# A change to a kernel

A Trainium2 kernel in raw Bass. Each change is traced through the code before it is run; then its result is given, and at the end why.

## The inputs

From the reference program:

~~~python
kernel_name = 'mk_gnn_preln_d4_gnn_r64_4bbb54'
~~~

The reference program's inputs, by name, type and shape:

~~~text
x: float32 [100000, 16]
src: int32 [50000]
dst: int32 [50000]
edge_attr_16: float32 [50000, 16]
edge_type_8: int32 [50000]
edge_type_90: int32 [50000]
edge_weight: float32 [50000]
L0_gnn_W1: float32 [16, 96]
L0_gnn_a_src1: float32 [3, 32]
L0_gnn_a_dst1: float32 [3, 32]
L0_gnn_b1: float32 [96]
L0_gnn_W2: float32 [96, 32]
L0_gnn_a_src2: float32 [1, 32]
L0_gnn_a_dst2: float32 [1, 32]
L0_gnn_b2: float32 [32]
L0_gnn_Wf: float32 [32, 16]
L0_gnn_bf: float32 [16]
L1_gnn_W1: float32 [8, 16, 32]
L1_gnn_root1: float32 [16, 32]
L1_gnn_b1: float32 [32]
L1_gnn_W2: float32 [8, 32, 16]
L1_gnn_root2: float32 [32, 16]
L1_gnn_b2: float32 [16]
L3_gnn_Ws: float32 [16, 16]
L3_gnn_Wa: float32 [1, 48]
L3_gnn_weight: float32 [30, 16, 16]
L3_gnn_w_comp: float32 [90, 30]
~~~

## The kernel

This version passes the check below. Parts that the changes do not touch are left out, as marked.

~~~python
from contextlib import ExitStack
import concourse.bass as bass
from concourse import mybir
ALU = mybir.AluOpType
ACT = mybir.ActivationFunctionType
F32 = mybir.dt.float32
F16 = mybir.dt.float16
I32 = mybir.dt.int32
U32 = mybir.dt.uint32
AX_X = mybir.AxisListType.X
P = 128
FEAT = 16
HEADS1, CH = 3, 32
HID = HEADS1 * CH
NREL, RELS, BASES = 8, 90, 30
C = 800
# ... lines 17 to 32 left out
        self.engine, self.sem, self.n = engine, sem, 0
# ... lines 34 to 37 left out
def hold(engine, sem, value):
    engine.wait_ge(sem, value)
    engine.nop(nofuse=True)
BATCH = 8
def paced(engine, landing, s, first=0):
# ... lines 43 to 53 left out
def gnn_kernel(nc, x, src, dst, edge_attr_16, edge_type_8, edge_type_90, edge_weight,
# ... lines 55 to 91 left out
    with ExitStack() as top:
# ... lines 93 to 98 left out
        before = sb("before", [P, P])
# ... lines 100 to 104 left out
        w1_dense = sb("w1_dense", [P, 8, HID])
# ... lines 106 to 120 left out
        earlier = sb("earlier", [P, 4, P], ctx=sorting)
# ... lines 122 to 131 left out
        with ExitStack() as ctx:
            def tmp(name, shape, dt=F32):
                return sb(name, shape, dt, ctx)
# ... lines 135 to 184 left out
            with nc.Block() as block:
# ... lines 186 to 255 left out
                def _(dve):
# ... lines 257 to 290 left out
                    v.tensor_tensor(w1_dense[:], bcast(w1_rep[:].unsqueeze(1), [P, 8, HID]),
# ... lines 292 to 332 left out
                    for k in range(3):
                        col = 1664 + FEAT * k
                        nc.tensor.matmul(ps[:, col:col + FEAT], wa_wide[:, k], ws_sb[:], start=True, stop=True)
                    nc.tensor.matmul(ps[0:RELS, 2048:2048 + FEAT * FEAT], comp_t[:],
                                     basis[:].rearrange("b i o -> b (i o)"), start=True, stop=True).then_inc(s_prods, 1)
                @block.scalar
                def _(act):
                    MANY = EP // 16 * 16
                    assert EREST % 8 == 0
                    act.wait_ge(s_cleared, 1)
                    for to, frm, landed in ((edge_i[:, 1], dst, s_edges), (edge_i[:, 0], src, s_edges),
                                            (edge_i[:, 2], edge_type_8, s_edges), (edge_i[:, 3], edge_type_90, s_edges),
                                            (weight, edge_weight, s_fields)):
                        by_row = frm[0:EP * T].rearrange("(p t) -> p t", t=T)
                        act.dma_start(to[0:MANY, :], by_row[0:MANY]).then_inc(landed, 16)
                        act.dma_start(to[MANY:EP, :], by_row[MANY:EP]).then_inc(landed, 16)
                        act.dma_start(to[EP:EP + 1, 0:EREST].rearrange("p (a t) -> p a t", a=8),
                                      frm[EP * T:E].rearrange("(p a t) -> p a t", p=1, a=8)).then_inc(landed, 16)
                    by_row = edge_attr_16[0:EP * T].rearrange("(p t) f -> p t f", t=T)
                    act.dma_start(attr[0:MANY], by_row[0:MANY]).then_inc(s_fields, 16)
                    act.dma_start(attr[MANY:EP], by_row[MANY:EP]).then_inc(s_fields, 16)
                    act.dma_start(attr[EP:EP + 1, 0:EREST].rearrange("p (a t) f -> p a (t f)", a=8),
                                  edge_attr_16[EP * T:E].rearrange("(p a t) f -> p a (t f)", p=1, a=8)
                                  ).then_inc(s_fields, 16)
                    act.wait_ge(s_rows_t, 1)
                    nc.scalar.copy(rows[:], ps[0:QT, 0:512].rearrange("q (k p) -> q k p", p=P)).then_inc(s_rows, 1)
                    act.wait_ge(s_rows_t, 2)
                    nc.scalar.copy(rows16[:], ps[0:QT, 512:1024].rearrange("q (k p) -> q k p", p=P)).then_inc(s_rows, 1)
                    act.wait_ge(s_prods, 1)
                    nc.scalar.copy(w_flat[:], ps[0:RELS, 2048:2048 + FEAT * FEAT].rearrange("r (i o) -> r i o", o=FEAT)
                                   ).then_inc(s_flat, 1)
        def ln_front(step, rows_in, t):
            v = nc.vector
            step.link(v.tensor_reduce(t["sum"], rows_in, AX_X, ALU.add))
            step.link(v.scalar_tensor_tensor(t["cent"], bcast(t["sum"].unsqueeze(2), rows_in.shape), -1.0 / FEAT,
                                             rows_in, ALU.mult, ALU.add))
            step.link(v.tensor_tensor(t["sq"], t["cent"], t["cent"], ALU.mult))
            step.link(v.tensor_reduce(t["var"], t["sq"], AX_X, ALU.add))
            return v.tensor_scalar(t["var"], t["var"], 1.0 / FEAT, EPS, ALU.mult, ALU.add)
        def ln_back(step, rows_out, t):
            v = nc.vector
            step.link(v.reciprocal(t["root"], t["root"]))
            return v.scalar_tensor_tensor(rows_out, t["cent"], 0.0, bcast(t["root"].unsqueeze(2), rows_out.shape),
                                          ALU.max, ALU.mult)
        def ln_buffers(ctx, q, tag, sets=1):
            made = []
            cent = sb(f"{tag}_ln_cent", [P, sets, q, FEAT], F32, ctx)
            sq = sb(f"{tag}_ln_sq", [P, q, FEAT], F32, ctx)
            small = sb(f"{tag}_ln_small", [P, sets, 3, q], F32, ctx)
            for b in range(sets):
                made.append({"sum": small[:, b, 0], "var": small[:, b, 1], "root": small[:, b, 2],
                             "cent": cent[:, b], "sq": sq[:]})
            return made
        with ExitStack() as ctx:
            def tmp(name, shape, dt=F32):
                return sb(f"a_{name}", shape, dt, ctx)
            def sem(name):
                return semaphore(ctx, f"a_{name}")
            TB = 7
            NB = T // TB
            Q = 80
            ND = C // Q
            COLS = Q * FEAT
            SUB = 16
            NSUB = C // SUB
            assert T - 2 * NB <= 6 * NSUB
            PER = Q // SUB
            hi = tmp("hi", [P, 2, TB, 2, P], F16)
            lo = tmp("lo", [P, 2, TB, LO], F16)
            cnt = tmp("cnt", [P, C])
            zero = tmp("zero", [P, C])
            start = tmp("start", [P, C])
            base_i = tmp("base_i", [P, 1], I32)
            base_f = tmp("base_f", [P, 1])
            qi = tmp("qi", [P, C], I32)
            qf = tmp("qf", [P, C])
            rem = tmp("rem", [P, C])
            off = tmp("off", [P, C])
            where = tmp("where", [P, C])
            home = tmp("home", [P, C])
# ... lines 413 to 419 stand in the diff
            row2 = tmp("row2", [P, 2, SUB, GAT2])
            t = ln_buffers(ctx, Q, "a", 2)
# ... lines 422 to 428 stand in the diff
            x_in, out_s = [sem("x_in0"), sem("x_in1")], [sem("out0"), sem("out1")]
            var_ok, root_ok, norm_ok, flip_ok, copy_ok = (sem(n) for n in ("var", "root", "norm", "flip", "copy"))
            score_ok, scored, row_ok, up_ok, exp_ok, act_ok, down_ok, row2_ok = (
                sem(n) for n in ("score", "scored", "row", "up", "exp", "act", "down", "row2"))
            out2_s = [sem("out2_0"), sem("out2_1")]
            gat_in = [sem(f"gat_in{n}") for n in range(T // BATCH)]
            with nc.Block() as block:
                @block.gpsimd
                def _(pool):
                    nc.gpsimd.iota(home[:], pattern=[[1, C]], base=SLOTS, channel_multiplier=ROWS,
                                   allow_small_or_imprecise_dtypes=True).then_inc(home_ok, 1)
                    for s in range(T):
                        part, turn_no = divmod(s - 2 * NB, 6)
                        joins = 4 * part + (0, 1, 1, 2, 3, 3)[turn_no]
                        if part < 0 and s % 2 == 0 and s >= 4:
                            hold(pool, hist_ok, s // 2 - 1)
                        elif joins > 0 and turn_no not in (2, 5):
                            hold(pool, act_ok, joins)
                        pool.indirect_dma_start(pay[:, s, 8:PAY], None, x,
                                                bass.IndirectOffsetOnAxis(gidx[:, s:s + 1], 0)
                                                ).then_inc(gat_in[s // BATCH], 16)
                    all_landed(pool, gat_in, 0, T)
                @block.vector
                def _(dve):
                    v = nc.vector
                    step = Steps(dve, step_s)
                    v.memset(zero[:], 0.0)
                    v.memset(xin[96:P], 0.0).then_inc(x_clear, 1)
                    for k in range(NB):
                        b = k % 2
                        if k >= 2:
                            hold(dve, hist_ok, k - 1)
                        for s in range(TB):
                            e = k * TB + s
                            v.tensor_scalar(hi[:, b, s], iota_hi[:], h_f[:, e:e + 1], None, ALU.is_equal)
                            last = v.tensor_scalar(lo[:, b, s], iota_lo[:], lo_f[:, e:e + 1], None, ALU.is_equal)
                        last.then_inc(onehot_ok, 1)
                    dve.wait_ge(hist_ok, NB)
                    step.link(v.tensor_copy(cnt[:].rearrange("p (j z) -> p j z", z=LO), counts))
                    step.link(v.tensor_tensor_scan(start[:], cnt[:], zero[:], 0.0, ALU.add, ALU.add))
                    v.tensor_copy(base_f[:], start[:, C - 1:C]).then_inc(total_ok, 1)
                    dve.wait_ge(base_ok, 1)
                    step.link(v.tensor_copy(base_i[:], ps[:, 1024:1025]))
                    step.link(v.tensor_copy(base_f[:], base_i[:]))
                    step.link(v.tensor_tensor(start[:], start[:], cnt[:], ALU.subtract))
                    step.link(v.tensor_scalar(start[:], start[:], base_f[:], None, ALU.add))
                    v.tensor_copy(plane[:, 0], start[:])
                    step.link(v.scalar_tensor_tensor(rem[:], start[:], -1.0, cnt[:], ALU.add, ALU.add))
                    step.link(v.tensor_scalar(qi[:], rem[:], 1.0 / T, None, ALU.mult))
                    step.link(v.tensor_copy(qf[:], qi[:]))
                    step.link(v.scalar_tensor_tensor(rem[:], qf[:], -float(T), rem[:], ALU.mult, ALU.add))
                    step.link(v.tensor_scalar(off[:], rem[:], 0.0, None, ALU.is_lt))
                    step.link(v.tensor_tensor(qf[:], qf[:], off[:], ALU.subtract))
                    step.link(v.scalar_tensor_tensor(rem[:], off[:], float(T), rem[:], ALU.mult, ALU.add))
                    step.link(v.tensor_scalar(off[:], rem[:], float(T), None, ALU.is_ge))
                    step.link(v.tensor_tensor(qf[:], qf[:], off[:], ALU.add))
                    step.link(v.scalar_tensor_tensor(rem[:], off[:], -float(T), rem[:], ALU.mult, ALU.add))
                    step.link(v.scalar_tensor_tensor(off[:], qf[:], float(T), start[:], ALU.mult, ALU.is_ge))
                    step.link(v.tensor_scalar(where[:], rem[:], -1.0, float(EXT), ALU.mult, ALU.add))
                    step.link(v.tensor_tensor(where[:], where[:], off[:], ALU.mult))
                    step.link(v.tensor_tensor(where[:], where[:], rem[:], ALU.add))
                    step.link(v.scalar_tensor_tensor(where[:], qf[:], float(ROWS), where[:], ALU.mult, ALU.add))
                    dve.wait_ge(home_ok, 1)
                    step.link(v.tensor_tensor(where[:], where[:], home[:], ALU.subtract))
                    step.link(v.scalar_tensor_tensor(where[:], cnt[:], 0.0, where[:], ALU.is_gt, ALU.mult))
                    step.link(v.tensor_tensor(where[:], where[:], home[:], ALU.add))
                    def front(k):
                        dve.wait_ge(x_in[k % 2], 16 * (k // 2 + 1))
                        ln_front(step, xin[:, k % 2], t[k % 2]).then_inc(var_ok, 1)
                    def back(k):
                        b = k % 2
                        if k >= 2:
                            dve.wait_ge(out_s[b], 16 * (k // 2))
                            dve.wait_ge(flip_ok, PER * (k - 1))
                        hold(dve, root_ok, k + 1)
                        view = norm[:, b].rearrange("p (q f) -> p q f", f=FEAT)
                        ln_back(step, view, t[b]).then_inc(norm_ok, 1)
                        v.tensor_copy(row[:, b, :, GAT1 - 1:GAT1], where[:, k * Q:(k + 1) * Q].unsqueeze(2))
                        hold(dve, norm_ok, k + 1)
                        v.tensor_copy(row[:, b, :, 0:FEAT], view).then_inc(row_ok, 1)
                    const = bcast(w2_const[:].unsqueeze(1).unsqueeze(1), [P, 2, 8, CH + 2])
                    def send(n):
                        b = n % 2
                        hold(dve, down_ok, n + 1)
                        if n >= 2:
                            hold(dve, out2_s[b], 16 * (n // 2))
                        v.tensor_tensor(row2[:, b].rearrange("p (a n) w -> p a n w", n=8), ps_o[:, :, :, 0:GAT2],
                                        const[:, :, :, 0:GAT2], ALU.add).then_inc(row2_ok, 1)
                    front(0)
                    back(0)
                    for n in range(NSUB):
                        k = n // PER
                        for u in range(4):
                            hold(dve, exp_ok, 4 * n + u + 1)
                            v.scalar_tensor_tensor(act_t[:, u], ex[:, u], 1.0, pos[:, u], ALU.min, ALU.add
                                                   ).then_inc(act_ok, 1)
                            if u == 0 and n:
                                send(n - 1)
                        if k + 1 < ND:
                            if n % PER == 1:
                                front(k + 1)
                            if n % PER == 2:
                                back(k + 1)
                    send(NSUB - 1)
                @block.tensor
                def _(pe):
                    mm = nc.tensor.matmul
                    for k in range(NB):
                        hold(pe, onehot_ok, k + 1)
                        for s in range(TB):
                            for j in range(2):
                                last = mm(ps[:, 512 * j:512 * j + LO], hi[:, k % 2, s, j], lo[:, k % 2, s],
                                          start=(k == 0 and s == 0), stop=(k == NB - 1 and s == TB - 1))
                        last.then_inc(hist_ok, 1)
                    hold(pe, total_ok, 1)
                    mm(ps[:, 1024:1025], later[:], base_f[:], start=True, stop=True).then_inc(base_ok, 1)
                    def flip(n):
                        k = n // PER
                        hold(pe, norm_ok, k + 1)
                        if n:
                            hold(pe, copy_ok, n)
                        for g in range(2):
                            c0 = P * (2 * (n % PER) + g)
                            last = nc.tensor.transpose(ps[:, FLIP + P * g:FLIP + P * (g + 1)],
                                                       norm[:, k % 2, c0:c0 + P], ident[:])
                        last.then_inc(flip_ok, 1)
                    def score(n):
# ... lines 556 to 562 stand in the diff
                        if u == 0:
# ... lines 564 to 579 stand in the diff
                            hold(pe, act_ok, 4 * n + u + 1)
                            for m in range(4):
                                node = 8 * (m % 2) + 2 * u + m // 2
                                last = mm(ps_o[:, node // 8, node % 8], act_t[:, u, P * m:P * (m + 1)], w2_ext[:],
                                          start=True, stop=True)
                            if u == 3:
                                last.then_inc(down_ok, 1)
                            if n + 1 < NSUB:
                                up(n + 1, u)
                        if n + 1 < NSUB:
                            score(n + 1)
                @block.scalar
# ... lines 592 to 600 stand in the diff
                        if k >= 2 and n % PER == 0:
                            act.wait_ge(out_s[k % 2], 16 * (k // 2))
                        view = ps[:, SCORE:SCORE + 6 * SUB].rearrange("p (q s) -> p q s", s=6)
                        c0 = SUB * (n % PER)
                        nc.scalar.copy(row[:, k % 2, c0:c0 + SUB, FEAT:FEAT + HEADS1], view[:, :, 0:HEADS1]
                                       ).then_inc(scored, 1)
                    def root(k):
                        hold(act, var_ok, k + 1)
# ... lines 609 to 614 stand in the diff
                            hold(act, up_ok, 4 * n + u + 1)
                            view = ps[0:HID, UP + 512 * u:UP + 512 * (u + 1)]
# ... lines 617 to 625 stand in the diff
                @block.sync
                def _(sp):
                    def load(k):
                        if k >= 2:
                            hold(sp, var_ok, k - 1)
                        sp.dma_start(xin[0:NPART, k % 2], x.rearrange("(p c) f -> p c f", c=C)[:, k * Q:(k + 1) * Q, :]
                                     ).then_inc(x_in[k % 2], 16)
                    sp.wait_ge(x_clear, 1)
                    load(0)
                    load(1)
                    for n in range(NSUB):
                        k = n // PER
                        if n % PER == PER - 1:
                            hold(sp, scored, n + 1)
                            hold(sp, row_ok, k + 1)
                            sp.dma_start(t_gat1.rearrange("(p c) f -> p c f", c=C)[:, k * Q:(k + 1) * Q, :], row[:, k % 2]
                                         ).then_inc(out_s[k % 2], 16)
                            if k + 2 < ND:
                                load(k + 2)
                        hold(sp, row2_ok, n + 1)
                        sp.dma_start(columns_of(t_gat2, SLOTS + SUB * n, SUB), row2[:, n % 2]).then_inc(out2_s[n % 2], 16)
                    for b in range(2):
                        sp.wait_ge(out_s[b], 16 * (ND // 2))
                        sp.wait_ge(out2_s[b], 16 * (NSUB // 2))
        with ExitStack() as ctx:
            def tmp(name, shape, dt=F32):
                return sb(f"c_{name}", shape, dt, ctx)
            def sem(name):
                return semaphore(ctx, f"c_{name}")
            TG = 4
            NGRP = T // TG
            W = TG * P
            hi = tmp("hi", [P, 2, TG, 2, P], F16)
            lo = tmp("lo", [P, 2, TG, LO], F16)
            apart = tmp("apart", [P, 2, W])
            hit = tmp("hit", [P, 2, 2, W])
            rows_d = tmp("rows_d", [P, 4, W])
            rows_h = tmp("rows_h", [P, 2, W], F16)
            junk = tmp("junk", [P, TG, W])
            junk2 = tmp("junk2", [P, TG, LO])
            found = tmp("found", [P, 2, 2, TG])
            pos = tmp("pos", [P, T], I32)
            ps = psum_all(ctx, "ps_c")
            table = ps[:, 0:1024].rearrange("p (j z) -> p j z", z=512)[:, :, 0:LO]
            rows_in = [sem(f"rows_in{n}") for n in range(4)]
            hrow_in = [sem(f"hrow_in{n}") for n in range(2)]
            hit_ok, onehot_ok, dup_ok, apart_ok, plane_ok = (sem(n) for n in ("hit", "onehot", "dup", "apart", "plane"))
            look_ok, used_ok, table_ok, pos_ok, sent = (sem(n) for n in ("look", "used", "table", "pos", "sent"))
            with nc.Block() as block:
                @block.sync
                def _(sp):
                    for g in range(NGRP):
                        if g >= 4:
                            hold(sp, dup_ok, g - 3)
                        sp.dma_start(rows_d[:, g % 4], row_dst[TG * g:TG * (g + 1)].rearrange("s j -> (s j)")
                                     .partition_broadcast(P)).then_inc(rows_in[g % 4], 16)
                        if g >= 2:
                            hold(sp, hit_ok, g - 1)
                        sp.dma_start(rows_h[:, g % 2], row_h[TG * g:TG * (g + 1)].rearrange("s j -> (s j)")
                                     .partition_broadcast(P)).then_inc(hrow_in[g % 2], 16)
                @block.gpsimd
                def _(pool):
                    for g in range(NGRP):
                        hold(pool, pos_ok, g + 1)
                        for s in range(TG):
                            e = TG * g + s
                            pool.indirect_dma_start(t_sort, bass.IndirectOffsetOnAxis(pos[:, e:e + 1], 0),
                                                    pay[:, e, :], None).then_inc(sent, 16)
                    pool.wait_ge(sent, 16 * T)
                @block.scalar
                def _(act):
                    def hits(g):
                        b = g % 2
                        hold(act, hrow_in[b], 16 * (g // 2 + 1))
                        if g:
                            hold(act, hit_ok, g)
                        for j in range(2):
                            last = nc.scalar.activation(apart[:, j], rows_h[:, b], ACT.Square, bias=h_away[:, j:j + 1])
                        last.then_inc(apart_ok, 1)
                        if g >= 2:
# ... lines 706 to 711 left out
                    for g in range(NGRP - 1):
# ... lines 713 to 716 left out
                        nc.scalar.copy(plane[:, (g + 1) % 2].rearrange("p (j z) -> p j z", z=LO), table
# ... lines 718 to 754 left out
                def _(pe):
                    mm = nc.tensor.matmul
                    for j in range(2):
                        mm(ps[:, 512 * j:512 * j + LO], ident[:], plane[:, 0, LO * j:LO * (j + 1)],
                           start=True, stop=True, skip_group_check=True)
                    for g in range(NGRP):
# ... lines 761 to 763 left out
                        if g < NGRP - 1:
                            hold(pe, onehot_ok, g + 1)
                            for s in range(TG):
                                for j in range(2):
                                    last = mm(ps[:, 512 * j:512 * j + LO], hi[:, b, s, j], lo[:, b, s],
# ... lines 769 to 771 left out
                        for s in range(TG):
# ... lines 773 to 776 left out
                            for j in range(2):
                                last = mm(ps[:, bank:bank + LO], hit[:, b, j, P * s:P * (s + 1)],
# ... lines 779 to 808 left out
        with ExitStack() as ctx:
            def tmp(name, shape, dt=F32):
                return sb(f"k_{name}", shape, dt, ctx)
# ... lines 812 to 815 left out
            COLS = Q * FEAT
# ... lines 817 to 826 left out
            norm_t = tmp("norm_t", [P, COLS])
# ... lines 828 to 832 left out
            var_ok, root_ok, norm_ok, flip_ok, copy_ok, prod_ok = (sem(n) for n in (
                "var", "root", "norm", "flip", "copy", "prod"))
            score_ok, x_in = sem("score"), sem("x_in")
            gat_in = [sem(f"gat_in{n}") for n in range(EARLY // BATCH)]
            with nc.Block() as block:
# ... lines 838 to 858 left out
                def _(dve):
# ... lines 860 to 905 left out
                    dve.wait_ge(score_ok, 2 * ND)
# ... lines 907 to 909 left out
                def _(pe):
                    mm = nc.tensor.matmul
# ... lines 912 to 914 left out
                    for k in range(ND):
                        hold(pe, norm_ok, k + 1)
                        if k:
                            hold(pe, copy_ok, k)
# ... lines 919 to 923 left out
                        hold(pe, copy_ok, k + 1)
                        if k:
                            hold(pe, score_ok, 2 * k)
                        for g in range(NG):
                            last = mm(ps[:, 1536 + 48 * g:1584 + 48 * g], norm_t[:, P * g:P * (g + 1)],
# ... lines 929 to 933 left out
                def _(act):
                    act.wait_ge(in_s, 32)
                    nc.scalar.copy(X[:, 0:Q], srt[:, 0:Q, PAY - FEAT:PAY]).then_inc(x_in, 1)
                    nc.scalar.copy(X[:, EXT], srt[:, 0, PAY - FEAT:PAY]).then_inc(x_in, 1)
                    nc.scalar.copy(X[:, Q:T], srt[:, Q:T, PAY - FEAT:PAY]).then_inc(x_in, 1)
                    for k in range(ND):
# ... lines 940 to 944 left out
                        nc.scalar.copy(norm_t[:], ps[:, 0:COLS]).then_inc(copy_ok, 1)
                        hold(act, prod_ok, k + 1)
                        view = ps[:, 1536:1536 + 6 * Q].rearrange("p (q s) -> p q s", s=6)
                        nc.scalar.copy(as1[:, k * Q:(k + 1) * Q], view[:, :, 0:HEADS1]).then_inc(score_ok, 1)
                        nc.scalar.copy(ad1[:, k * Q:(k + 1) * Q], view[:, :, HEADS1:2 * HEADS1]).then_inc(score_ok, 1)
        with ExitStack() as ctx:
            def tmp(name, shape, dt=F32):
                return sb(f"g1_{name}", shape, dt, ctx)
# ... lines 953 to 985 left out
            flip_ok, copy_ok, up_ok, exp_ok, act_ok, down_ok, row_ok = (sem(n) for n in (
                "flip", "copy", "up", "exp", "act", "down", "row"))
# ... lines 988 to 998 left out
            with nc.Block() as block:
# ... lines 1000 to 1016 left out
                def _(pe):
                    mm = nc.tensor.matmul
                    def flip(n):
                        if n:
                            hold(pe, copy_ok, n)
                        hold(pe, mix_ok, n // PER + 1)
                        for g in range(8):
                            q = Q * (n % PER) + 2 * g
                            last = nc.tensor.transpose(ps[0:HID, P * g:P * (g + 1)],
                                                       mix[:, q:q + 2, :].rearrange("p a f -> p (a f)"), ident[:])
                        last.then_inc(flip_ok, 1)
                    flip(0)
                    for n in range(NCH):
                        hold(pe, copy_ok, n + 1)
                        for u in range(4):
# ... lines 1032 to 1035 left out
                            for j in range(2):
                                at = 512 * (u % 2) + 256 * j
                                last = mm(to[:, 256 * j:256 * (j + 1)], w1_half[:, u // 2].rearrange("p h c -> p (h c)"),
                                          mix_t[:, at:at + 256], start=True, stop=True)
                            last.then_inc(up_ok, 1)
                        if (n + 1) % PER and n + 1 < NCH:
                            flip(n + 1)
                        if n:
                            hold(pe, row_ok, n)
                        for u in range(4):
                            hold(pe, act_ok, 4 * n + u + 1)
                            for m in range(4):
                                node = 2 * (4 * (u % 2) + m) + u // 2
                                last = mm(ps_o[:, node // 8, node % 8], act_t[:, u, P * m:P * (m + 1)], w2_ext[:],
# ... lines 1050 to 1057 left out
                        if ("extend", 8) in edge_at.get(n, []):
# ... lines 1059 to 1063 left out
                            for h in range(HEADS1):
                                mm(ps[:, 896 + FEAT * h:896 + FEAT * (h + 1)], reach_t[:, h],
                                   S[:, 8, FEAT * h:FEAT * (h + 1)], start=True, stop=True)
                                last = mm(ps[:, 896 + HF + h:897 + HF + h], reach_t[:, h],
                                          S[:, 8, Z0 + h:Z0 + h + 1], start=True, stop=True)
                            last.then_inc(ext_ok, 1)
                        if (n + 1) % PER == 0 and n + 1 < NCH:
                            flip(n + 1)
                @block.scalar
                def _(act):
                    def copy(n):
                        hold(act, flip_ok, n + 1)
                        nc.scalar.copy(mix_t[:], ps[0:HID, 0:8 * P]).then_inc(copy_ok, 1)
                    def edges(n):
                        for what, i in edge_at.get(n, []):
                            w = widths[i]
                            if what == "extend":
                                hold(act, at_ok, 1)
                                nc.scalar.copy(reach_t[:].rearrange("p h q -> p (h q)"),
# ... lines 1083 to 1095 left out
                    copy(0)
                    for n in range(NCH):
# ... lines 1098 to 1105 left out
                        if n + 1 < NCH:
                            copy(n + 1)
# ... lines 1108 to 1255 left out
        with ExitStack() as ctx:
            def tmp(name, shape, dt=F32):
                return sb(f"g2_{name}", shape, dt, ctx)
# ... lines 1259 to 1292 left out
            mix_ok, elu_ok, ready_ok, flip_ok, copy_ok, prod_ok, var_ok, root_ok, row_ok = (
                sem(n) for n in ("mix", "elu", "ready", "flip", "copy", "prod", "var", "root", "row"))
# ... lines 1295 to 1310 left out
            with nc.Block() as block:
# ... lines 1312 to 1338 left out
                def _(pe):
                    mm = nc.tensor.matmul
                    mm(ps[:, 3584:3585], back[:], ad2[:, EXT, :], start=True, stop=True).then_inc(lead_ok, 1)
                    hold(pe, const_ok, 1)
                    for n in range(NCH):
                        b = n % 2
                        hold(pe, ready_ok, n + 1)
                        if n:
                            hold(pe, copy_ok, n)
# ... lines 1348 to 1352 left out
                        hold(pe, copy_ok, n + 1)
# ... lines 1354 to 1356 left out
                        for lo, hi in ((0, 512), (512, QN * FEAT)):
                            mm(ps[:, base + lo:base + hi], ones_1[:],
                               const_1[:].rearrange("o q f -> o (q f)")[:, lo:hi], start=True, stop=False,
                               skip_group_check=True)
                        for g in range(QN // 4):
                            col = base + 64 * g
                            last = mm(ps[:, col:col + 64], flipped[:, P * g:P * (g + 1)],
# ... lines 1364 to 1366 left out
                        if n == 28:
# ... lines 1368 to 1373 left out
                            mm(ps[:, 3840:3840 + M0], reach_t[:], S[:, widths[-1], 0:M0], start=True, stop=True
                               ).then_inc(ext_ok, 1)
                @block.scalar
                def _(act):
# ... lines 1378 to 1397 left out
                    for n in range(NCH):
# ... lines 1399 to 1401 left out
                        nc.scalar.copy(flipped[:], ps[:, 0:QN * CH]).then_inc(copy_ok, 1)
                        if n == 28:
# ... lines 1404 to 1407 left out
                            nc.scalar.copy(reach_t[:], ps[:, 3712:3712 + P]).then_inc(att_ok, 1)
# ... lines 1409 to 1574 left out
        def relation_pass(tag, table, table_out, F, CW, weights, root, bias, NR, norm, setup):
            EXPAND = NREL * F // P
            ES = 8
# ... lines 1578 to 1587 left out
            with ExitStack() as ctx:
                def tmp(name, shape, dt=F32):
                    return sb(f"{tag}_{name}", shape, dt, ctx)
# ... lines 1591 to 1612 left out
                step_s, expand_ok, lift_ok, drop_ok, turn_ok, y_in, sum_ok, tail_ok, ext_ok = (
                    sem(n) for n in ("step", "expand", "lift", "drop", "turn", "y_in", "sum", "tail", "ext"))
                flip_ok, copy_ok, prod_ok, used_ok, var_ok, root_ok, row_ok, zero_ok, zeroed, key_ok, keys_ok, key_out = (
                    sem(n) for n in ("flip", "copy", "prod", "used", "var", "root", "row", "zero", "zeroed", "key",
                                     "keys", "key_out"))
                ends_ok, carry_ok = sem("ends"), sem("carry")
                with nc.Block() as block:
# ... lines 1620 to 1661 left out
                    def _(pe):
                        mm = nc.tensor.matmul
# ... lines 1664 to 1675 left out
                        def turn(e, q, g):
                            hold(pe, drop_ok, g + 1)
                            for s in range(BS):
                                col = 3584 + 256 * (e % 2) + CW * (BS * q + s)
                                for a in range(EXPAND):
                                    k = s * EXPAND + a
                                    last = mm(ps[:, col:col + CW], msg_t[:, g % 2, P * k:P * (k + 1)], weights(a),
                                              start=(a == 0), stop=(a == EXPAND - 1))
                            last.then_inc(turn_ok, 1)
# ... lines 1685 to 1692 left out
                        for n in range(NCH):
                            hold(pe, hs_in[n % 2], 16 * (n // 2 + 1))
                            if n:
                                hold(pe, copy_ok, n)
# ... lines 1697 to 1702 left out
                            if n == 0:
                                hold(pe, ends_ok, 1)
                                mm(ps[:, 2400:2408], chain[:], ends[:, 0], start=True, stop=True)
                                mm(ps[:, 2408:2416], chain_t[:], ends[:, 1], start=True, stop=True).then_inc(carry_ok, 1)
                            for i, s in sub_at.get(n, []):
# ... lines 1708 to 1712 left out
                                for q in range(NB):
                                    lift(e, q)
                                    if q:
                                        turn(e, q - 1, g0 + q - 1)
                                turn(e, NB - 1, g0 + NB - 1)
                            hold(pe, copy_ok, n + 1)
# ... lines 1719 to 1721 left out
                            for g in range(QN * F // P):
                                last = mm(ps[:, PROD + w * g:PROD + w * (g + 1)], flipped[:, P * g:P * (g + 1)],
# ... lines 1724 to 1726 left out
                        mm(ps[:, 2304:2304 + CW], chain[:], Y[:, (NE - 1) % 2, widths[-1], :],
                           start=True, stop=True).then_inc(ext_ok, 1)
                    @block.scalar
                    def _(act):
                        batch = 0
                        if setup:
                            hold(act, key_ok, 1)
                            nc.scalar.copy(rows[:].rearrange("q k j p -> q (k j p)"), ps[0:T // 4, 0:1024]
                                           ).then_inc(keys_ok, 1)
                        for n in range(NCH):
# ... lines 1737 to 1739 left out
                            nc.scalar.copy(flipped[:], ps[:, 0:QN * F]).then_inc(copy_ok, 1)
# ... lines 1741 to 1743 left out
                            for i, s in sub_at.get(n, []):
                                e = first[i] + s
                                for q in range(NB):
# ... lines 1747 to 1750 left out
                                    nc.scalar.copy(msg_t[:, g % 2], ps[:, 2560 + 512 * (g % 2):3072 + 512 * (g % 2)]
# ... lines 1752 to 1757 left out
                                nc.scalar.copy(Y[:, i % 2, 1 + ES * s:1 + ES * (s + 1), :],
# ... lines 1759 to 1878 left out
        with ExitStack() as ctx:
            def tmp(name, shape, dt=F32):
                return sb(f"r2_{name}", shape, dt, ctx)
# ... lines 1882 to 1884 left out
            ES = 4
# ... lines 1886 to 1908 left out
            flip_ok, copy_ok, prod_ok, used_ok, var_ok, root_ok, row_ok = (
                sem(n) for n in ("flip", "copy", "prod", "used", "var", "root", "row"))
            with nc.Block() as block:
# ... lines 1912 to 1939 left out
                def _(pe):
                    mm = nc.tensor.matmul
# ... lines 1942 to 1950 left out
                    def product(e):
# ... lines 1952 to 1955 left out
                        for j in range(2):
                            last = mm(ps[:, at + 256 * j:at + 256 * (j + 1)], lifted[:, e % 2],
                                      bd_rel2[:, 2 * j:2 * j + 2].rearrange("p s w -> p (s w)"), start=True, stop=True)
                        last.then_inc(product_ok, 1)
                    for n in range(NCH):
                        hold(pe, hs_in[n % 2], 16 * (n // 2 + 1))
                        if n:
                            hold(pe, copy_ok, n)
# ... lines 1964 to 1975 left out
                        hold(pe, copy_ok, n + 1)
                        if n:
                            hold(pe, used_ok, n)
                        for g in range(QN * F // P):
                            last = mm(ps[:, ROOT + 64 * g:ROOT + 64 * (g + 1)], flipped[:, P * g:P * (g + 1)],
# ... lines 1981 to 1983 left out
                    mm(ps[:, EXTRA:EXTRA + CW], chain[:], Y[:, (NE - 1) % 2, widths[-1], :],
                       start=True, stop=True).then_inc(ext_ok, 1)
                @block.scalar
                def _(act):
                    for n in range(NCH):
# ... lines 1989 to 1991 left out
                        nc.scalar.copy(flipped[:], ps[:, 0:QN * F]).then_inc(copy_ok, 1)
                        for i, s in sub_at.get(n, []):
# ... lines 1994 to 1997 left out
                            nc.scalar.copy(lifted[:, e % 2], ps[:, LIFT:LIFT + P]).then_inc(drop_ok, 1)
# ... lines 1999 to 2072 left out
        ES = 8
        NSUB = T // ES
        D_, E_, H_ = 5.0, 0.9, 0.1
        with ExitStack() as ctx:
            def tmp(name, shape, dt=F32):
                return sb(f"l2_{name}", shape, dt, ctx)
# ... lines 2079 to 2106 left out
            with nc.Block() as block:
# ... lines 2108 to 2132 left out
                def _(sp):
# ... lines 2134 to 2140 left out
                    for e in range(NSUB):
# ... lines 2142 to 2150 left out
                def _(pe):
# ... lines 2152 to 2154 left out
                    for e in range(NSUB):
# ... lines 2156 to 2164 left out
                def _(act):
                    for e in range(NSUB):
# ... lines 2167 to 2171 left out
                        nc.scalar.copy(rows[:, e % RR].rearrange("p s f -> p (s f)"), ps[:, 512 * b:512 * b + ES * FEAT]
                                       ).then_inc(rows_ok, 1)
                @block.vector
                def _(dve):
# ... lines 2176 to 2197 left out
                    for e in range(NSUB):
# ... lines 2199 to 2227 left out
            def tmp(name, shape, dt=F32):
                return sb(f"d7_{name}", shape, dt, ctx)
# ... lines 2230 to 2289 left out
        with ExitStack() as ctx:
            def tmp(name, shape, dt=F32):
                return sb(f"l3_{name}", shape, dt, ctx)
# ... lines 2293 to 2316 left out
            with nc.Block() as block:
# ... lines 2318 to 2336 left out
                def _(sp):
                    sp.dma_start(fin[0:NP].rearrange("(p c) f -> p c f", c=C), XD[:]).then_inc(dense_out, 16)
                    for e in range(NSUB):
# ... lines 2340 to 2349 left out
                def _(pe):
                    mm = nc.tensor.matmul
                    mm(ps[:, 2048:2049], back[:], v_dst[:, EXT:EXT + 1], start=True, stop=True).then_inc(lead_ok, 1)
                    for e in range(NSUB):
# ... lines 2354 to 2358 left out
                        for s in range(ES):
                            at = 2048 * (e % 2) + 256 * s
                            last = mm(ps[:, at:at + 256], pick[:, e % 2, s], w_rel[:].rearrange("p i o -> p (i o)"),
# ... lines 2362 to 2364 left out
                    hold(pe, mats_used, NSUB)
                    mm(ps[:, 0:FEAT], chain[:], Y[:, (NE - 1) % 2, widths[-1], :], start=True, stop=True
                       ).then_inc(ext_ok, 1)
                @block.vector
                def _(dve):
# ... lines 2370 to 2389 left out
                    for i in range(NE):
                        b, w = i % 2, widths[i]
                        all_landed(dve, gat_in, QN * i, QN * i + w)
                        for s in range(subs[i]):
                            e = first[i] + s
                            cols = slice(QN * i + ES * s, QN * i + ES * (s + 1))
                            if e + 1 < NSUB:
# ... lines 2397 to 2445 left out
~~~

## The check

Each version is built for the chip and then run in the instruction-level simulator with its race detector on. The run must end, and the outputs must be finite and agree with the reference within bounds. A version can fail by a data race, a semaphore race, a deadlock, NaN or inf, wrong values, a read of memory that it has not written, or a refusal by the build. The simulator fills memory that was never written with NaN and refuses most reads of bytes that still belong to an earlier tile. The race detector takes semaphore waits and drains, with what follows from them, as order. Queue order serves between TensorE's matmuls and transposes, except in the row-tile case below; on another engine it does not order a compute instruction's write after an earlier compute instruction's read, whatever the distance. It also counts as data races, when nothing orders them, two engines on one PSUM bank and 32-partition quadrant, reads included; two matmuls from different row tiles of one tiling mode into one bank and quadrant; and two Pool instructions in which different Q7 cores both read or both write the same 16 partitions, the cores being counted from each operand's start partition. A wait on an engine's compute instruction covers its earlier compute instructions. Most reads of SBUF or PSUM bytes last written under another tensor's name are refused, padding included.

## Change 1, to the kernel above

~~~diff
--- before.py
+++ after.py
@@ -413,7 +413,7 @@
             xin = tmp("xin", [P, 2, Q, FEAT])
             row = tmp("row", [P, 2, Q, GAT1])
             norm = tmp("norm", [P, 2, COLS])
-            norm_t = tmp("norm_t", [P, 2, SUB * FEAT])
+            norm_t = tmp("norm_t", [P, 3, SUB * FEAT])
             pos = tmp("pos", [HID, 4, 512])
             ex = tmp("ex", [HID, 4, 512])
             act_t = tmp("act_t", [HID, 4, 512])
@@ -422,7 +422,7 @@
             ps = psum_all(ctx, "ps_a")
             counts = ps[:, 0:1024].rearrange("p (j z) -> p j z", z=512)[:, :, 0:LO]
             onehot_ok, hist_ok, total_ok, base_ok = sem("onehot_ok"), sem("hist_ok"), sem("total_ok"), sem("base_ok")
-            FLIP, SCORE, UP = 1024, 1280, 1536
+            FLIP, SCORE, UP = 1024, 3584, 1536
             ps_o = ps[:, 0:1024].rearrange("p (a z) -> p a z", z=512)[:, :, 0:8 * (CH + 2)].rearrange(
                 "p a (n w) -> p a n w", w=CH + 2)
             home_ok, x_clear, step_s = sem("home_ok"), sem("x_clear"), sem("step")
@@ -556,7 +556,7 @@
                         if n:
                             hold(pe, scored, n)
                         for g in range(2):
-                            last = mm(ps[:, SCORE + 48 * g:SCORE + 48 * (g + 1)], norm_t[:, n % 2, P * g:P * (g + 1)],
+                            last = mm(ps[:, SCORE + 48 * g:SCORE + 48 * (g + 1)], norm_t[:, n % 3, P * g:P * (g + 1)],
                                       bd_score[:].rearrange("p j s -> p (j s)"), start=True, stop=True)
                         last.then_inc(score_ok, 1)
                     def up(n, u):
@@ -564,16 +564,17 @@
                             hold(pe, copy_ok, n + 1)
                         to = ps[0:HID, UP + 512 * u:UP + 512 * (u + 1)]
                         for j in range(2):
-                            last = mm(to[:, 256 * j:256 * (j + 1)], w1_dense[:, 2 * u + j], norm_t[:, n % 2],
+                            last = mm(to[:, 256 * j:256 * (j + 1)], w1_dense[:, 2 * u + j], norm_t[:, n % 3],
                                       start=True, stop=True)
                         last.then_inc(up_ok, 1)
                     flip(0)
+                    flip(1)
                     for u in range(4):
                         up(0, u)
                     score(0)
                     for n in range(NSUB):
-                        if n + 1 < NSUB:
-                            flip(n + 1)
+                        if n + 2 < NSUB:
+                            flip(n + 2)
                         if n:
                             hold(pe, row2_ok, n)
                         for u in range(4):
@@ -592,9 +593,9 @@
                 def _(act):
                     def turn(n):
                         hold(act, flip_ok, n + 1)
-                        if n >= 2:
-                            hold(act, score_ok, n - 1)
-                        nc.scalar.copy(norm_t[:, n % 2], ps[:, FLIP:FLIP + SUB * FEAT]).then_inc(copy_ok, 1)
+                        if n >= 3:
+                            hold(act, score_ok, n - 2)
+                        nc.scalar.copy(norm_t[:, n % 3], ps[:, FLIP:FLIP + SUB * FEAT]).then_inc(copy_ok, 1)
                     def take_scores(n):
                         k = n // PER
                         hold(act, score_ok, n + 1)
@@ -609,6 +610,7 @@
                         nc.scalar.activation(t[k % 2]["root"], t[k % 2]["var"], ACT.Sqrt).then_inc(root_ok, 1)
                     root(0)
                     turn(0)
+                    turn(1)
                     for n in range(NSUB):
                         k = n // PER
                         for u in range(4):
@@ -617,9 +619,9 @@
                             nc.scalar.activation(pos[:, u], view, ACT.Relu, bias=b1_col[:, 1:2],
                                                  scale=1.0 / SELU_ALPHA)
                             nc.scalar.activation(ex[:, u], view, ACT.Exp, bias=b1_col[:, 0:1]).then_inc(exp_ok, 1)
-                            if u == 0 and n + 1 < NSUB:
-                                turn(n + 1)
-                            if u == 1:
+                            if u == 1 and n + 2 < NSUB:
+                                turn(n + 2)
+                            if u == 2:
                                 take_scores(n)
                         if n % PER == 1 and k + 1 < ND:
                             root(k + 1)
~~~

### Trace

**Step 1. The hunks in order.**
- `norm_t` grows from 2 to 3 slots of SUB * FEAT = 256 fp32, which is 1 KiB more per partition.
- `SCORE` moves from column 1280 to 3584; `FLIP` (1024) and `UP` (1536) stay.
- `score` and `up` index `norm_t` by `n % 3`.
- PE adds `flip(1)` to its prologue, and loop trip n issues `flip(n + 2)` in place of `flip(n + 1)`.
- ACT's `turn(n)` holds `score_ok` at n - 2 from n = 3 on and writes slot `n % 3`.
- ACT adds `turn(1)` to its prologue; in the loop `turn(n + 2)` stands at u == 1 and `take_scores(n)` at u == 2.

Constants: PER = 5, ND = 10, NSUB = 50.

**Step 2. PSUM columns.** A bank holds 512 fp32 columns. `ps_o` lies in banks 0 and 1, `FLIP` 1024..1279 in bank 2, and `UP` 1536 + 512u in banks 3 to 6, ending at 3583. The new score columns are 3584..3679, two groups of 48, in bank 7. Are they out of range? Per partition there are 8 banks, so 4096 columns, and other phases use columns such as 3840 through the same helper. They are in range, and each matmul stays within one bank.

Does anything else in this phase touch bank 7? The printed and diff lines show only `score` writing it and `take_scores` reading it. The view it reads from covers 6 * 16 = 96 columns, exactly the 96 that `score` writes, so no unwritten or foreign bytes are read.

**Step 3. Bank 7 collisions.** Could PE write scores while ACT reads them? `score(n)` does `hold(pe, scored, n)`, and `scored` reaches n only when the copy in `take_scores(n - 1)` completes. `take_scores(n)` holds `score_ok` at n + 1, whose increment is on the last of the two matmuls. Both directions are ordered. The Trainium skill's PSUM page says two engines on one bank and quadrant must be kept apart by semaphore; both waits here are on the producing instructions.

**Step 4. Bank 2.** Moving the scores out leaves only `base_ok`'s column 1024 and the flips. DVE reads column 1024 into `base_i`; `flip(0)` waits for `norm_ok` 1, a later DVE instruction, and that covers the read. `flip(1)` holds `copy_ok` 1, so `turn(0)` has finished reading. `flip(2)` in trip 0 holds `copy_ok` 2, so `turn(1)` has finished. In general `flip(n)` follows `turn(n - 1)`, and `turn(n)` holds `flip_ok` n + 1. One flip buffer suffices, since the flips alternate strictly with the turns. The earlier flip cannot overwrite an uncopied one.

**Step 5. The ring of three `norm_t` slots.** `turn(m)` overwrites what `turn(m - 3)` wrote. Its readers are `up(m - 3, 0..3)` and `score(m - 3)`.
- m = 3: `hold(act, score_ok, 1)`, which is `score(0)` done. PE issued `up(0, u)` before it, and MATMULs complete in program order, so those reads are over too.
- m = 25: the hold is 23, meaning `score(22)` is done; slot 25 % 3 = 1 = 22 % 3.
- m = 49: the hold is 47, meaning `score(46)` is done; 49 % 3 = 1 = 46 % 3.

Read side: `up(n, 0)` holds `copy_ok` n + 1, and `score(n)` follows all four `up(n, u)` on the same queue. The slots 0, 1, 2 are first written by turns 0, 1, 2 before any `up` reads them. Two ACT writes of a slot are ordered through PE by the same `score_ok` wait.

**Step 6. Prologue progress.** PE: `flip(0)` needs `norm_ok` 1 (DVE `back(0)`, needing `root_ok` 1 from ACT's `root(0)`). ACT does `turn(0)`, giving `copy_ok` 1, which frees `flip(1)`: 1 // 5 = 0, so `norm_ok` 1 is enough. ACT's `turn(1)` then takes `flip_ok` 2. PE's four `up(0, u)` need `copy_ok` 1, and `score(0)` needs nothing more. There is no cycle.

**Step 7. Does the earlier flip lock at a chunk border?** At trip n = 3 PE first does `flip(5)`, which holds `norm_ok` 2. That comes from `back(1)`, which DVE issues at the end of its trip 2 (`n % PER == 2`).
- DVE's trip 2 needs `exp_ok` up to 12. ACT's trip 2 needs `up_ok` 12, and `up(2, 3)` is issued in PE's trip 1.
- ACT's trip 2 holds `turn(4)`, needing `flip_ok` 5; `flip(4)` opens PE's trip 2 with `norm_ok` 1 and `copy_ok` 4, the latter from `turn(3)` in ACT's trip 1. It also holds `take_scores(2)`, needing `score_ok` 3, from the end of PE's trip 1.
- `send(1)` in DVE's trip 2 needs `down_ok` 2, from PE's trip 1.
- `back(1)` needs `root_ok` 2. `root(1)` ends ACT's trip 1 and needs `var_ok` 2 from `front(1)`, which ends DVE's trip 1.

Nothing there needs PE's trip 3, so `norm_ok` 2 arrives. The margin is just one trip.

**Step 8. Middle borders.** For chunk 2, `flip(10)` opens PE's trip 8. `back(2)` ends DVE's trip 7 and waits for `out_s[0]` 16 and `flip_ok` 5. The store of chunk 0 is SP's n = 4, needing `scored` 5 (ACT trip 4, u == 2) and `row_ok` 1; SP before that needs only `row2_ok` 4. `front(2)` at DVE's trip 6 needs `load(2)`, issued right after that store. `norm[:, 0]` is overwritten only after flips 0..4, and `flip_ok` 5 says exactly that, since the flips still run in order. The pattern repeats every five trips.

**Step 9. The moved `take_scores`.** Does u == 2 starve PE? `score(n + 1)` at the end of PE's trip n holds `scored` n + 1, from ACT's trip n at u == 2. To reach it ACT needs `up_ok` 4n + 3 (PE's trip n - 1) and `turn(n + 2)`, whose flip opens PE's trip n. ACT's u == 3 pass, which PE's last `act_ok` needs, comes after `take_scores(n)`, and that needs only `score_ok` n + 1 from trip n - 1. At n = 10 it also waits for `out_s[0]` 16, a store of n = 4. No loop forms.

**Step 10. Last trips and the rest.** `flip(49)` is in PE's trip 47 and `turn(49)` in ACT's; trips 48 and 49 skip both. `take_scores(49)` takes `score_ok` 50 from PE's trip 48. The counts match.

Reuse of `pos` and `ex`: `up(n + 1, u)` follows `act_ok` 4n + u + 1, so ACT's next write comes after DVE's read. Each of these semaphores has one incrementing engine, so no wait can be met by other increments.

Space grows by 1 KiB; the total cannot be formed from the printed lines.

**Step 11. Weighing.** No fault was found. The riskiest access is `turn(m)` writing slot `m % 3`, closed by `hold(act, score_ok, n - 2)`; next is `flip(5)` against `back(1)`, closed by the `n % PER == 2` placement. What remains is the unseen SBUF total. The forecast is that the version will pass.

Verdict before the run: it passes the check (chance of passing: 91 in 100).

### Result

The version passed the check. It also gave the right result on a Trainium2 chip.

## Why change 1 passed

A near version failed with a data race:

~~~text
PsumBankConflict: PSUM bank conflict (core 0): Activation READ(ps_a) and the earlier PE WRITE(ps_a) both use PSUM bank 2, partitions 0-31, and nothing orders them: the earlier instruction is PE instruction #813 and engine Activation is only synchronized with PE instructions through #803.
Prior Instruction I-4930 :  PE Matmult out=[dt.float32@ps_a_set+1328:[[4096, 128], [1, 48]]] in=[dt.float32@bd_score_set:[[48, 128], [1, 48]], dt.float32@a_norm_t_set+128:[[768, 128], [1, 128]]] start_tensor_calc=True stop_tensor_calc=True tile_size=(128, 128) tile_position=(0, 0)  update:S[a_score]++1
[cut]
~~~

From that version to this one:

~~~diff
--- before.py
+++ after.py
@@ -423,5 +423,5 @@
             counts = ps[:, 0:1024].rearrange("p (j z) -> p j z", z=512)[:, :, 0:LO]
             onehot_ok, hist_ok, total_ok, base_ok = sem("onehot_ok"), sem("hist_ok"), sem("total_ok"), sem("base_ok")
-            FLIP, SCORE, UP = 1024, 1280, 1536
+            FLIP, SCORE, UP = 1024, 3584, 1536
             ps_o = ps[:, 0:1024].rearrange("p (a z) -> p a z", z=512)[:, :, 0:8 * (CH + 2)].rearrange(
                 "p a (n w) -> p a n w", w=CH + 2)
~~~

The weakest place is PSUM bank 2 in the prologue. PE issues `flip(0)`, `flip(1)`, eight `up` matmuls, then `score(0)`, while ACT's `turn(1)` copies the flip columns 1024..1279. `turn(1)` waits only for `flip_ok` 2; nothing makes `score(0)` wait for it.

With `SCORE` at 1280 both touch bank 2. The message names the write: `ps_a_set+1328` is 1280 + 48, the second score matmul, and `a_norm_t_set+128` lies in slot 0. PE #813 stands ten after #803: eight `up` matmuls and two score matmuls, which fits `flip(1)`'s last transpose at #803. So the ACT read is likely `turn(1)`, which the message does not name.

`SCORE` = 3584 puts the scores in bank 7, touched in this phase's printed lines only by `score` and `take_scores`, and these are ordered by `scored` and `score_ok`.

Before the change, `flip(1)` was issued after `score(0)`, so `turn(1)`'s wait on `flip_ok` covered the score matmuls. The added `flip(1)` and `turn(1)` took that cover away.

The rule is in the check's text and on the PSUM skill page: two engines on one bank and quadrant need an order, disjoint columns included.

The trace in hindsight. Steps 3 and 4 decide: the scores leave bank 2, which keeps only column 1024 and the flips, and bank 7 is ordered both ways by `scored` and `score_ok`. The trace did not work out that `turn(1)` against `score(0)` is the pair the move separates. The recount agrees: `turn` holds of 1, 23 and 47, `flip(5)` in trip 3 against `back(1)` in trip 2, and `score_ok` 50 from trip 48. Step 10 left the space total open because of left-out lines; the build settles it. Step 2's claim that nothing else in this phase uses bank 7 rests on the printed lines.

To carry over. When a producer is issued further ahead, check which accesses its old place in the queue had ordered: a wait on `flip_ok` covers only the PE instructions issued before that flip, and a score left in the same bank and quadrant after it needs another bank or a wait, its own or an earlier one, that orders it with the turn's read.
